# Output-store loop on the sync queue rolled over both batch halves, and the sigmoid warm-up and bias wait on the scalar engine rearranged

A Trainium2 kernel in raw Bass, reviewed for correctness before it was run.

## The reference

~~~python
import numpy as np
import jax
import jax.numpy as jnp
def _softmax(x, axis=-1):
    return jax.nn.softmax(x, axis=axis)
def _gelu(x):
    return jax.nn.gelu(x, approximate=True)
def _silu(x):
    return jax.nn.silu(x)
def _sigmoid(x):
    return jax.nn.sigmoid(x)
def _layernorm(x, axis=-1, eps=1e-05):
    m = jnp.mean(x, axis=axis, keepdims=True)
    v = jnp.var(x, axis=axis, keepdims=True)
    return (x - m) / jnp.sqrt(v + eps)
def _scatter_add(tgt, idx, src, axis=0):
    return tgt.at[idx].add(src)
def _segment_sum(src, seg, n):
    return jax.ops.segment_sum(src, seg, n)
kernel_name = 'mk_rec_standalone_d1_rec_r8_160355'
def setup_inputs(seed: int=0):
    np.random.seed(seed)
    _w = jnp.asarray
    def _rec_inputs():
        import jax
        import jax.numpy as jnp
        _rk = jax.random.key(seed)
        r_x = jax.random.bernoulli(jax.random.fold_in(_rk, 1), 0.0009984, (512, 10202)).astype(jnp.float32)
        return r_x
    r_x = _rec_inputs()
    def _L0_rec_setup():
        import jax, jax.numpy as jnp
        import numpy as np
        VOCAB = 10202
        DIM = 32
        BATCH = 512
        key = jax.random.key(seed)
        k1, k2 = jax.random.split(key)
        x = (jax.random.uniform(k1, (BATCH, VOCAB), dtype=jnp.float32) < 0.001).astype(jnp.float32)
        w = jax.random.normal(k2, (VOCAB, DIM), dtype=jnp.float32) * 0.05
        b = jnp.zeros((DIM,), dtype=jnp.float32)
        return {'x': x, 'w': w, 'b': b}
    _L0_rec_all = _L0_rec_setup()
    _L0_rec_in = {k: v for k, v in _L0_rec_all.items() if k in ('w', 'b')}
    del _L0_rec_all
    return {'r_x': r_x, 'L0_rec_w': _L0_rec_in['w'], 'L0_rec_b': _L0_rec_in['b']}
def reference(r_x, L0_rec_w, L0_rec_b):
    import jax
    import jax.numpy as jnp
    def _L0_rec_ref(x, w, b):
        import jax, jax.numpy as jnp
        import numpy as np
        VOCAB = 10202
        DIM = 32
        BATCH = 512
        h = jax.nn.sigmoid(x @ w + b)
        y_pred = jax.nn.sigmoid(h @ w.T)
        return y_pred
    y = _L0_rec_ref(r_x, L0_rec_w, L0_rec_b)
    return y
_drawn_inputs = setup_inputs
def setup_inputs(seed=0):
    import zlib
    import numpy as np
    out = dict(_drawn_inputs(seed))
    spreads = {'L0_rec_b': (0.0, 2.0)}
    factors = {'r_x': 8.0}
    for name, (base, spread) in spreads.items():
        noise = np.random.default_rng([zlib.crc32(name.encode()), seed]).standard_normal(out[name].shape)
        drawn = base * np.exp(spread * noise) if base else spread * noise
        out[name] = jnp.asarray(drawn.astype(out[name].dtype))
    for name, factor in factors.items():
        out[name] = (out[name] * factor).astype(out[name].dtype)
    return out
~~~

## The kernel before

This version passed the check below.

~~~python
from contextlib import ExitStack
import concourse.bass as bass
from concourse import mybir
P = 128
GROUPS = 4
D = 32
PARTS = 3
BATCH, VOCAB = 512, 10202
HALVES = 2
HB = BATCH // HALVES
TILES = -(-VOCAB // P)
FULL = TILES - 1
TAIL = VOCAB - FULL * P
CHUNK = 8
CHUNKS = TILES // CHUNK
BANK = 512
PAIR = 2
PAIR_BUFFERS = 2
ROUND = 2 * PAIR * BANK
ROUNDS = -(-VOCAB // ROUND)
PAIRS = ROUND // (PAIR * BANK)
TURN = 8
TURN_BUFFERS = 2
TURNS = TILES // TURN
BTILES = HB // P
SLOTS = BTILES * ROUNDS
SPLIT_STEPS = 4
assert CHUNKS * CHUNK == TILES == TURNS * TURN and TURNS % TURN_BUFFERS == 0
F32 = mybir.dt.float32
BF16 = mybir.dt.bfloat16
ALU = mybir.AluOpType
ACT = mybir.ActivationFunctionType
def autoencoder(nc, x_main, x_tail, w_main, w_tail, bias, y):
    with ExitStack() as ctx:
        def sb(name, shape, dt=F32):
            return ctx.enter_context(nc.sbuf_tensor(name, shape, dt))
        def psum(name, shape):
            return ctx.enter_context(nc.psum_tensor(name, shape, F32))
        def sem(name):
            return ctx.enter_context(nc.semaphore(name))
        x_sb = sb("x_sb", [P, CHUNKS, CHUNK * HB])
        y_sb = sb("y_sb", [P, SLOTS, ROUND])
        w_sb = sb("w_sb", [P, TILES * D])
        w_rest = sb("w_rest", [P, TURN_BUFFERS, TURN, D])
        w_parts = sb("w_parts", [P, TURN_BUFFERS, TURN, PARTS * D], BF16)
        wT_parts = sb("wT_parts", [PARTS * D, TILES * P], BF16)
        partial_sb = sb("partial_sb", [P, HB])
        h_sb = sb("h_sb", [PARTS * D, HB])
        h_rest = sb("h_rest", [PARTS * D, HB])
        h_parts = sb("h_parts", [PARTS * D, PARTS, HB], BF16)
        bias_sb = sb("bias_sb", [PARTS * D, 1])
        ident = sb("ident", [P, P], BF16)
        warm = sb("warm", [PARTS * D, 1])
        join = sb("join", [P, PARTS * D])
        logits_ps = psum("logits_ps", [P, PAIR_BUFFERS, PAIR, BANK])
        turned_ps = psum("turned_ps", [P, TURN_BUFFERS, BANK])
        partial_ps = psum("partial_ps", [P, BANK])
        total_ps = psum("total_ps", [P, BANK])
        w_loaded = sem("w_loaded")
        w_tail_loaded = sem("w_tail_loaded")
        w_tail_cleared = sem("w_tail_cleared")
        bias_loaded = sem("bias_loaded")
        x_loaded = [sem(f"x_loaded{c}") for c in range(CHUNKS)]
        masks_cleared = sem("masks_cleared")
        masks_step = sem("masks_step")
        w_split = sem("w_split")
        w_parts_free = sem("w_parts_free")
        turned_free = sem("turned_free")
        x_free = sem("x_free")
        partial_copied = sem("partial_copied")
        total_ready = sem("total_ready")
        h_ready = sem("h_ready")
        h_split = sem("h_split")
        logits_ready = sem("logits_ready")
        logits_free = sem("logits_free")
        y_stored = [sem(f"y_stored{q}") for q in range(ROUNDS)]
        MASK_STEPS = 1 + GROUPS
        X_DMAS = [1] * (CHUNKS - 1) + [2]
        def turned(buf):
            return turned_ps[0:PARTS * D, buf, :].bitcast(BF16)
        block = ctx.enter_context(nc.Block())
        @block.sync
        def _(sp):
            sp.dma_start(w_sb[:, 0:FULL * D], w_main[:, :]).then_inc(w_loaded, 16)
            sp.sem_inc(x_free, CHUNKS)
            with sp.Fori(0, HALVES) as half:
                for c in range(CHUNKS):
                    sp.wait_ge(x_free, half * CHUNKS + (c + 1))
                    first, last = c * CHUNK, min((c + 1) * CHUNK, FULL)
                    sp.dma_start(x_sb[:, c, 0:(last - first) * HB],
                                 x_main[half, :, first * HB:last * HB]).then_inc(x_loaded[c], 16)
                sp.dma_start(x_sb[0:TAIL, CHUNKS - 1, (CHUNK - 1) * HB:CHUNK * HB],
                             x_tail[half, :, :]).then_inc(x_loaded[CHUNKS - 1], 16)
            for half in range(HALVES):
                with sp.Fori(0, BTILES) as btile:
                    for q in range(ROUNDS):
                        width = min(ROUND, VOCAB - q * ROUND)
                        sp.wait_ge(logits_free, PAIR_BUFFERS + half * SLOTS * PAIRS
                                   + btile * (ROUNDS * PAIRS) + (q + 1) * PAIRS)
                        sp.dma_start(y[half, btile, :, q * ROUND:q * ROUND + width],
                                     y_sb[:, btile * ROUNDS + q, 0:width]).then_inc(y_stored[q], 16)
            for q in range(ROUNDS):
                sp.wait_ge(y_stored[q], 16 * HALVES * BTILES)
        @block.gpsimd
        def _(pool):
            pool.memset(w_sb[:, FULL * D:TILES * D], 0.0).then_inc(w_tail_cleared, 1)
            pool.memset(ident[:, :], 0.0).then_inc(masks_cleared, 1)
            pool.memset(join[:, :], 0.0).then_inc(masks_cleared, 1)
            pool.wait_ge(masks_cleared, 2)
            pool.affine_select(out=ident[:, :], in_=ident[:, :], compare_op=ALU.not_equal, fill=1.0,
                               base=0, pattern=[[-1, P]], channel_multiplier=1).then_inc(masks_step, 1)
            join_v = join[:, :].rearrange("p (g d) -> p g d", g=PARTS)
            for g in range(GROUPS):
                pool.wait_ge(masks_step, g + 1)
                pool.affine_select(out=join_v, in_=join_v, compare_op=ALU.not_equal, fill=1.0,
                                   base=-g * D, pattern=[[0, PARTS], [-1, D]],
                                   channel_multiplier=1).then_inc(masks_step, 1)
        @block.tensor
        def _(pe):
            pe.sem_inc(w_parts_free, TURN_BUFFERS)
            pe.wait_ge(masks_step, MASK_STEPS)
            with pe.Fori(0, TURNS // TURN_BUFFERS) as n:
                for buf in range(TURN_BUFFERS):
                    pe.wait_ge(w_split, n * (TURN_BUFFERS * SPLIT_STEPS) + (buf + 1) * SPLIT_STEPS)
                    pe.wait_ge(turned_free, n * TURN_BUFFERS + (buf + 1))
                    for i in range(TURN):
                        last = nc.tensor.transpose(turned(buf)[:, i * P:(i + 1) * P],
                                                   w_parts[:, buf, i, :], ident[:, :])
                    last.then_inc(w_parts_free, 1)
            with pe.Fori(0, HALVES) as half:
                for c in range(CHUNKS):
                    pe.wait_ge(x_loaded[c], (half + 1) * (16 * X_DMAS[c]))
                    for i in range(CHUNK):
                        t = c * CHUNK + i
                        g, rows = t % GROUPS, P if t < FULL else TAIL
                        last = nc.tensor.matmul(partial_ps[g * D:(g + 1) * D, 0:HB],
                                                w_sb[0:rows, t * D:(t + 1) * D],
                                                x_sb[0:rows, c, i * HB:(i + 1) * HB],
                                                start=t < GROUPS, stop=t >= TILES - GROUPS)
                    last.then_inc(x_free, 1)
                pe.wait_ge(partial_copied, half + 1)
                nc.tensor.matmul(total_ps[0:PARTS * D, 0:HB], join[:, :], partial_sb[:, :],
                                 start=True, stop=True).then_inc(total_ready, 1)
                pe.wait_ge(turned_free, TURN_BUFFERS + TURNS)
                with pe.Fori(0, BTILES) as btile:
                    pe.wait_ge(h_split, half * SPLIT_STEPS + SPLIT_STEPS)
                    for q in range(ROUNDS):
                        for pair in range(PAIRS):
                            pe.wait_ge(logits_free, half * (SLOTS * PAIRS) + btile * (ROUNDS * PAIRS)
                                       + (q * PAIRS + pair + 1))
                            for i in range(PAIR):
                                v = q * ROUND + (pair * PAIR + i) * BANK
                                for part in range(PARTS):
                                    last = nc.tensor.matmul(
                                        logits_ps[:, pair % PAIR_BUFFERS, i, :],
                                        h_parts[:, part, bass.ts(btile, P)], wT_parts[:, v:v + BANK],
                                        start=part == 0, stop=part == PARTS - 1)
                            last.then_inc(logits_ready, 1)
        @block.vector
        def _(dve):
            def split(whole, rest, parts, done, before):
                nc.vector.tensor_copy(parts[0], whole).then_inc(done, 1)
                dve.wait_ge(done, before + 1)
                nc.vector.tensor_tensor(rest, whole, parts[0], ALU.subtract).then_inc(done, 1)
                dve.wait_ge(done, before + 2)
                nc.vector.tensor_copy(parts[1], rest).then_inc(done, 1)
                dve.wait_ge(done, before + 3)
                nc.vector.tensor_tensor(parts[2], rest, parts[1], ALU.subtract).then_inc(done, 1)
            dve.wait_ge(w_loaded, 16)
            dve.wait_ge(w_tail_loaded, 16)
            with dve.Fori(0, TURNS // TURN_BUFFERS) as n:
                for buf in range(TURN_BUFFERS):
                    dve.wait_ge(w_parts_free, n * TURN_BUFFERS + (buf + 1))
                    split(w_sb[:, bass.ds(n * (TURN_BUFFERS * TURN * D) + buf * TURN * D, TURN * D)]
                          .rearrange("p (t d) -> p t d", d=D), w_rest[:, buf, :, :],
                          [w_parts[:, buf, :, s * D:(s + 1) * D] for s in range(PARTS)],
                          w_split, n * (TURN_BUFFERS * SPLIT_STEPS) + buf * SPLIT_STEPS)
            with dve.Fori(0, HALVES) as half:
                dve.wait_ge(x_free, half * CHUNKS + 2 * CHUNKS)
                nc.vector.tensor_copy(partial_sb[:, :], partial_ps[:, 0:HB]).then_inc(partial_copied, 1)
                dve.wait_ge(h_ready, half + 1)
                split(h_sb[:, :], h_rest[:, :], [h_parts[:, s, :] for s in range(PARTS)],
                      h_split, half * SPLIT_STEPS)
        @block.scalar
        def _(act):
            act.wait_ge(w_tail_cleared, 1)
            act.dma_start(w_sb[0:TAIL, FULL * D:TILES * D], w_tail[:, :]).then_inc(w_tail_loaded, 16)
            for g in range(PARTS):
                act.dma_start(bias_sb[g * D:(g + 1) * D, :], bias[:, :]).then_inc(bias_loaded, 16)
            act.sem_inc(turned_free, TURN_BUFFERS)
            act.sem_inc(logits_free, PAIR_BUFFERS)
            act.wait_ge(bias_loaded, 16 * PARTS)
            nc.scalar.activation(warm[:, :], bias_sb[:, :], ACT.Sigmoid)
            with act.Fori(0, TURNS // TURN_BUFFERS) as n:
                for buf in range(TURN_BUFFERS):
                    act.wait_ge(w_parts_free, n * TURN_BUFFERS + (TURN_BUFFERS + buf + 1))
                    nc.scalar.activation(
                        wT_parts[:, bass.ds(n * (TURN_BUFFERS * TURN * P) + buf * TURN * P, TURN * P)],
                        turned(buf), ACT.Copy).then_inc(turned_free, 1)
            for half in range(HALVES):
                act.wait_ge(total_ready, half + 1)
                nc.scalar.activation(h_sb[:, :], total_ps[0:PARTS * D, 0:HB], ACT.Sigmoid,
                                     bias=bias_sb[:, 0:1]).then_inc(h_ready, 1)
                with act.Fori(0, BTILES) as btile:
                    for q in range(ROUNDS):
                        if half > 0:
                            act.wait_ge(y_stored[q], 16 * half * BTILES)
                        for pair in range(PAIRS):
                            act.wait_ge(logits_ready, half * SLOTS * PAIRS + btile * (ROUNDS * PAIRS)
                                        + (q * PAIRS + pair + 1))
                            nc.scalar.activation(
                                y_sb[:, btile * ROUNDS + q, pair * PAIR * BANK:(pair + 1) * PAIR * BANK],
                                logits_ps[:, pair % PAIR_BUFFERS, :, :],
                                ACT.Sigmoid).then_inc(logits_free, 1)
def kernel(r_x, L0_rec_w, L0_rec_b):
    import numpy as np
    import concourse.bacc as bacc
    from concourse.bass_utils import run_bass_kernel_spmd
    x, w, b = (np.asarray(a) for a in (r_x, L0_rec_w, L0_rec_b))
    x_main = x[:, :FULL * P].reshape(HALVES, HB, FULL, P).transpose(0, 3, 2, 1)
    x_tail = x[:, FULL * P:].reshape(HALVES, HB, TAIL).transpose(0, 2, 1)
    w_main = w[:FULL * P].reshape(FULL, P, D).transpose(1, 0, 2)
    arrays = {
        "x_main": np.ascontiguousarray(x_main).reshape(HALVES, P, FULL * HB),
        "x_tail": np.ascontiguousarray(x_tail),
        "w_main": np.ascontiguousarray(w_main).reshape(P, FULL * D),
        "w_tail": np.ascontiguousarray(w[FULL * P:]),
        "bias": b.reshape(D, 1),
    }
    nc = bacc.Bacc("TRN2", target_bir_lowering=False, num_devices=1)
    ins = [nc.dram_tensor(name, a.shape, F32, kind="ExternalInput").ap() for name, a in arrays.items()]
    y = nc.dram_tensor("y", (HALVES, BTILES, P, VOCAB), F32, kind="ExternalOutput").ap()
    autoencoder(nc, *ins, y)
    r = run_bass_kernel_spmd(nc, [arrays], core_ids=[0])
    return r.results[0]["y"].reshape(BATCH, VOCAB)
~~~

## The change

The sync engine's output stores become one runtime loop over the two batch halves instead of two unrolled copies, which shortens its instruction stream. Each store still waits on the running count of `logits_free`, written as an affine expression of the two loop registers. On the scalar engine, the throwaway sigmoid that brings in the activation table now reads a column of the on-chip `join` mask instead of the DMA-loaded bias. The bias wait moves to just before the hidden-layer sigmoid, so weight-transpose evacuation need not wait for the bias transfers.

~~~diff
--- before.py
+++ after.py
@@ -49,9 +49,9 @@
         h_rest = sb("h_rest", [PARTS * D, HB])
         h_parts = sb("h_parts", [PARTS * D, PARTS, HB], BF16)
         bias_sb = sb("bias_sb", [PARTS * D, 1])
         ident = sb("ident", [P, P], BF16)
-        warm = sb("warm", [PARTS * D, 1])
+        warm = sb("warm", [P, 1])
         join = sb("join", [P, PARTS * D])
         logits_ps = psum("logits_ps", [P, PAIR_BUFFERS, PAIR, BANK])
         turned_ps = psum("turned_ps", [P, TURN_BUFFERS, BANK])
         partial_ps = psum("partial_ps", [P, BANK])
@@ -90,14 +90,14 @@
                     sp.dma_start(x_sb[:, c, 0:(last - first) * HB],
                                  x_main[half, :, first * HB:last * HB]).then_inc(x_loaded[c], 16)
                 sp.dma_start(x_sb[0:TAIL, CHUNKS - 1, (CHUNK - 1) * HB:CHUNK * HB],
                              x_tail[half, :, :]).then_inc(x_loaded[CHUNKS - 1], 16)
-            for half in range(HALVES):
+            with sp.Fori(0, HALVES) as half:
                 with sp.Fori(0, BTILES) as btile:
                     for q in range(ROUNDS):
                         width = min(ROUND, VOCAB - q * ROUND)
-                        sp.wait_ge(logits_free, PAIR_BUFFERS + half * SLOTS * PAIRS
-                                   + btile * (ROUNDS * PAIRS) + (q + 1) * PAIRS)
+                        sp.wait_ge(logits_free, half * (SLOTS * PAIRS) + btile * (ROUNDS * PAIRS)
+                                   + (PAIR_BUFFERS + (q + 1) * PAIRS))
                         sp.dma_start(y[half, btile, :, q * ROUND:q * ROUND + width],
                                      y_sb[:, btile * ROUNDS + q, 0:width]).then_inc(y_stored[q], 16)
             for q in range(ROUNDS):
                 sp.wait_ge(y_stored[q], 16 * HALVES * BTILES)
@@ -188,16 +188,17 @@
             for g in range(PARTS):
                 act.dma_start(bias_sb[g * D:(g + 1) * D, :], bias[:, :]).then_inc(bias_loaded, 16)
             act.sem_inc(turned_free, TURN_BUFFERS)
             act.sem_inc(logits_free, PAIR_BUFFERS)
-            act.wait_ge(bias_loaded, 16 * PARTS)
-            nc.scalar.activation(warm[:, :], bias_sb[:, :], ACT.Sigmoid)
+            act.wait_ge(masks_step, MASK_STEPS)
+            nc.scalar.activation(warm[:, :], join[:, 0:1], ACT.Sigmoid)
             with act.Fori(0, TURNS // TURN_BUFFERS) as n:
                 for buf in range(TURN_BUFFERS):
                     act.wait_ge(w_parts_free, n * TURN_BUFFERS + (TURN_BUFFERS + buf + 1))
                     nc.scalar.activation(
                         wT_parts[:, bass.ds(n * (TURN_BUFFERS * TURN * P) + buf * TURN * P, TURN * P)],
                         turned(buf), ACT.Copy).then_inc(turned_free, 1)
+            act.wait_ge(bias_loaded, 16 * PARTS)
             for half in range(HALVES):
                 act.wait_ge(total_ready, half + 1)
                 nc.scalar.activation(h_sb[:, :], total_ps[0:PARTS * D, 0:HB], ACT.Sigmoid,
                                      bias=bias_sb[:, 0:1]).then_inc(h_ready, 1)
~~~

## The check

The check is the build for the chip, then a run in the instruction-level simulator with its race detector on. The run must end, and the outputs must be finite and agree with the reference within bounds. The ways it can end:

A. it passes
B. a data race: two accesses to the same memory (SBUF, PSUM or DRAM) that nothing orders, a PSUM bank conflict among them
C. a semaphore race: a wait that different increments can meet, or an increment or clear that is not ordered with a wait and can change what the wait sees
D. deadlock or hang: instructions wait on each other for ever, whether the build finds the cycle, the simulator stops, or the run times out
E. NaN or inf turns up in an output or on the way
F. wrong values: finite, but they differ from the reference by more than the check allows
G. a read of memory that was never written or still holds another tile's data, or an access out of bounds
H. the build refuses the kernel: no space, an operand or instruction that the hardware rules do not allow, or a check of the builder such as low-precision accumulation
I. the chip stops the program with an error

## The review, before the run

**Rolled store loop, wait values.** The constants are SLOTS = 10, ROUNDS = 5, PAIRS = 2, BTILES = 2 and PAIR_BUFFERS = 2. The new wait is `half * (SLOTS * PAIRS) + btile * (ROUNDS * PAIRS) + (PAIR_BUFFERS + (q + 1) * PAIRS)`, or 20·half + 10·btile + 4 + 2q.
- The first store waits for 4: 2 initial credits plus the two activations of round 0.
- Half 0, btile 1, q = 4 waits for 22. Half 1, btile 0, q = 0 waits for 24.
- The last store waits for 42, which is 2 + 2·2·5·2, every increment there is.
- Each value equals the old one. Only ACT increments `logits_free`, in program order, so each count identifies its activations.

**Rolled store loop, addresses.** `y[half, btile, :, ...]` now takes two loop registers; before, it took one register and a constant. The `half` stride is 2·128·10202 = 2,611,712 elements and the `btile` stride is 1,305,856. The whole tensor is about 20.9 MB, so nothing approaches 32 bits. Both indices stay in 0..1. The last round's width is 10202 − 8192 = 2010, inside its row. `x_main[half, ...]` already uses a register index on this engine. PE already combines `half` and `btile` in nested-loop waits. Two register dimensions in one DRAM access pattern are the only form not seen before.

**`y_sb` reuse.** The slot is `btile * ROUNDS + q`, reused only in half 1. ACT keeps `act.wait_ge(y_stored[q], 16 * half * BTILES)`, which is 32. Only the two half-0 stores of round q can bring the count there: a half-1 store of that round needs `logits_free` increments that ACT makes after passing this wait. Waiting for the full sum makes it harmless that two DMAs share the semaphore. The final wait of 64 matches four stores per q.

**Warm-up read of `join`.** Pool clears `join`, then runs one select on `ident` and four on `join`, each incrementing `masks_step`. The select for g waits for g + 1, so the chain is serial. ACT's `act.wait_ge(masks_step, MASK_STEPS)` waits for 5, the increment of the last write to `join`. Nothing writes `join` later, and PE only reads it. All 128 partitions were cleared, so the read is initialised and holds zeros and ones.

`warm` is now `[P, 1]`, matching `join[:, 0:1]` in partitions and count. It costs the same bytes per partition and nobody reads it.

**Bias.** The three DMAs fill partitions 0–95 and bring `bias_loaded` to 48. `act.wait_ge(bias_loaded, 16 * PARTS)` still precedes the only remaining reader, the hidden sigmoid, on the same engine. No other buffer took its ordering from the earlier position of that wait.

**Deadlock.** Pool waits only on its own semaphores, so ACT's new wait on it always ends. ACT issues the w-tail DMA, the bias DMAs and both credit increments before that wait. DVE and PE can therefore progress until they need `turned_free`. SP still issues all x loads before the stores. Half-1 loads need only `x_free` from half-0 matmuls, which do not depend on stores.

**Unchanged and safe.**
- PSUM is 4 + 2 + 1 + 1 = 8 banks.
- SBUF is about 205,000 bytes per partition, under roughly 208 KiB.
- `turned_free` credits and the evacuation waits are untouched. `w_parts_free` reaches 2 + 10 and ACT's last wait is 12.
- The split into three bf16 parts, the accumulation flags and the sigmoid inputs are the same, so numerics do not move.

**Least trusted place.** This is the two-register DRAM destination `y[half, btile, ...]`. A restriction in the builder would show as a refusal, and a bad lowering as wrong rows. The affine register arithmetic elsewhere in the kernel argues against both.

Chances: A 93%, B 1.5%, C 0.5%, D 0.5%, E 0.3%, F 1%, G 0.7%, H 2.3%, I 0.2%.
Forecast: A.

## The result

The version passed the check.

## Which parts matter

Each of these was run through the same check:

- the change without its part at lines 98 to 99 (from `sp.wait_ge(logits_free, PAIR_BUFFERS + half * SLOTS * PAIRS`) of the kernel before: passed the check
- the change without its part at lines 192 to 193 (from `act.wait_ge(bias_loaded, 16 * PARTS)`) of the kernel before: was refused by the build ("AssertionError: activation partition size mismatch: AP[0] has 128 partitions, AP[1] has 96 partitions /   line 234, in kernel: autoencoder(nc, *ins, y) /   line 184, in autoencoder: @block.scalar")
- the change without its part at lines 200 to 200 (from `for half in range(HALVES):`) of the kernel before: failed with a data race ("RaceCondition: Single-core race (core 0) / READ(bias_sb) without proper synchronization with prior op WRITE(bias_sb) that updates bias_loaded to 16, but this READ only waited on bias_loaded >= 0. The prior op is SDMA packets on HWDGE queue of Activation (qActDynamicHW) engines 0,1,2,3,4,5,6,7,8,9,10,11,12,13,14,15 (#1 on engine 0). / Prior Instruction I-651 : ACT DMACopy out=[dt.float32@bias_sb_set:[[1, 32], [1, 1]]] in=[dt.float32@bias_set:[[1, 32], [1, 1]]] queue=qActDynamicHW mode=Copy oob_is_err=True cce_op=AluOpType.bypass single_packet=False ant_dg")

## Why

The version passed, and two of the three runs with a part left out pin down the scalar-engine half of the change.

**Bias order.** The only remaining reader of `bias_sb` is the hidden sigmoid with `bias=bias_sb[:, 0:1]`. Its order comes from `act.wait_ge(bias_loaded, 16 * PARTS)`, now placed just before `for half in range(HALVES):`. Three DMAs of 16 bring the semaphore to 48, and 48 is the full sum, so every one has landed. The Trainium skill ("DMA: Bandwidth & Descriptors") says that an intermediate value does not tell which bytes have arrived.

Leaving out the re-inserted wait failed with a data race: "this READ only waited on bias_loaded >= 0". The three bias DMAs are issued from ACT itself, and that gave no order. `total_ready` does not cover these DMAs either. Dropping the old wait without placing the new one is the slip that breaks this kernel.

**Warm-up shapes.** `warm` grew to `[P, 1]` because its input is now `join[:, 0:1]`, with 128 partitions. Keeping the old `bias_sb` input was refused: "AP[0] has 128 partitions, AP[1] has 96 partitions". The two edits must travel together. The reverse mismatch, a 96-partition `warm` with `join` as input, was not run.

**Warm-up order.** `act.wait_ge(masks_step, MASK_STEPS)` waits for 5. Pool's select on `ident` gives 1. Each `join` select waits for `g + 1` and adds 1, so 5 is reached only after the last write to `join`. The memset is ordered before them by `pool.wait_ge(masks_cleared, 2)`. A wait of 4 would leave the last select unordered with the read (not run). Pool waits only on its own semaphores, so ACT's new wait closes no cycle.

**Store counts.** With `half` and `btile` as registers, the wait is 20·half + 10·btile + 4 + 2q. It starts at 4 and ends at 42. ACT adds 2 credits and 2·2·5·2 = 40 more, so 42 is reached and nothing is left over. At half 1, btile 0, q = 0 the value is 24: 2 credits, 20 from half 0 and 2 from the new round. A value one lower would let the store read the second pair's columns of `y_sb` before ACT wrote them (not run).

The version with the old expression under the new loop also passed. The regrouping of terms is therefore not what makes the loop correct; both forms give the same numbers.

**Reuse of `y_sb`.** Half 1 overwrites the ten slots. ACT waits with `act.wait_ge(y_stored[q], 16 * half * BTILES)`, which is 32, the full sum of the two half-0 stores of that round. A half-1 store of the same round needs activations that ACT issues after first passing this wait, so it cannot supply the count early. `half` is still a Python integer on ACT, and its unrolled loop is unchanged.

**Addresses.** `y[half, btile, :, ...]` takes two loop registers in one DRAM pattern. The build took it and the outputs agreed with the reference.

**Not settled.** The rolled `sp.Fori` over halves and the larger `warm` were not left out separately. No run shows a timing, so whether the earlier warm-up or the shorter instruction stream saves anything is open.

## On a chip

The pass gives no time, so whether the warm-up sigmoid hides the table load, about 2.7 µs for each switch of table set by the Trainium skill ("ScalarE: Activation LUTs"), is not run. The same page describes the sigmoid as a piecewise cubic with an error budget of its own, and nothing shown compares chip values of this kernel with the reference.

## The review in hindsight

The forecast was right, and the deciding step was to count instead of trusting the new form: "The first store waits for 4", then 24 at the start of half 1 and 42 at the end, against all 42 increments. The remark "Each value equals the old one" follows from the algebra and agrees with the run in which the old expression under the new loop also passed.

The bias step was also right. The review said that the moved wait "still precedes the only remaining reader, the hidden sigmoid, on the same engine", and the run without that wait raced at that read. It tied `warm` and `join[:, 0:1]` together by partition count, which matches the build's refusal when the old wait and input were put back under the larger `warm`.

One argument was weak. It closed the two-register store address with "The affine register arithmetic elsewhere in the kernel argues against both". The kernel before has at most one loop register in each DMA address and sums of two only in semaphore waits, which says little about how two registers in one DMA address are lowered. The review named this as its least trusted place and kept 2.3% for a refusal, which was proportionate; the pass settles it for the build and the simulator.

## What to carry to other kernels

When a wait is moved later, list every read and write that used to sit behind it and find the line that still orders each one. Here the run without the re-inserted wait raced, although the engine that read the bytes had issued the DMA itself. When an activation's input is swapped for a buffer with another partition count, change the output with it; the build refused such a mismatch here. When an unrolled loop becomes a register loop, compute the wait at the first, boundary and last trips and compare each with the increments due by then, and the last with the total; the grouping of the terms did not matter here, because both forms give the same number on every trip.
